# A change to a kernel

A Trainium2 kernel in Tile. Each change is traced through the code before it is run; then its result is given, and at the end why.

## The inputs

From the reference program:

~~~python
kernel_name = 'mk_seq_preln_d1_jaxref_r4_85541d'
_drawn_inputs = setup_inputs
def setup_inputs(seed: int=0):
    np.random.seed(seed)
    _w = jnp.asarray
    def _L0_attn_setup():
        import jax, jax.numpy as jnp
        import numpy as np
        B, T, D, H = (64, 128, 256, 256)
        key = jax.random.key(seed)
        k1, k2, k3 = jax.random.split(key, 3)
        scale = 0.02
        return {'x': jax.random.normal(k1, (B, T, D), dtype=jnp.float32), 'Wi': jax.random.normal(k2, (H, D), dtype=jnp.float32) * scale, 'bi': jnp.zeros((H,), dtype=jnp.float32), 'Wh': jax.random.normal(k3, (H, H), dtype=jnp.float32) * scale, 'bh': jnp.zeros((H,), dtype=jnp.float32)}
    _L0_attn_in = _L0_attn_setup()
    def _L0_ffn_setup():
        import jax, jax.numpy as jnp
        import numpy as np
        B, T, D = (4, 512, 256)
        H, DH, E, SEL = (8, 64, 5, 2)
        def _topk_mask(logits, k):
            _, idx = jax.lax.top_k(logits, k)
            return jnp.sum(jax.nn.one_hot(idx, logits.shape[-1], dtype=logits.dtype), axis=-2)
        key = jax.random.key(seed)
        ks = jax.random.split(key, 7)
        s = 0.02
        x = jax.random.normal(ks[0], (B, T, D), dtype=jnp.float32)
        Wq = jax.random.normal(ks[1], (D, H * DH), dtype=jnp.float32) * s
        Wk = jax.random.normal(ks[2], (D, H * DH), dtype=jnp.float32) * s
        Ws = jax.random.normal(ks[3], (D, H * E), dtype=jnp.float32) * s
        Wd = jax.random.normal(ks[4], (D, H * E), dtype=jnp.float32) * s
        Wv = jax.random.normal(ks[5], (E, D, DH), dtype=jnp.float32) * s
        Wo = jax.random.normal(ks[6], (E, DH, D), dtype=jnp.float32) * s
        return {'x': x, 'Wq': Wq, 'Wk': Wk, 'Ws': Ws, 'Wd': Wd, 'Wv': Wv, 'Wo': Wo}
    _L0_ffn_in = _L0_ffn_setup()
    _d = {'L0_attn_x': _L0_attn_in['x'], 'L0_attn_Wi': _L0_attn_in['Wi'], 'L0_attn_bi': _L0_attn_in['bi'], 'L0_attn_Wh': _L0_attn_in['Wh'], 'L0_attn_bh': _L0_attn_in['bh'], 'L0_ffn_Wq': _L0_ffn_in['Wq'], 'L0_ffn_Wk': _L0_ffn_in['Wk'], 'L0_ffn_Ws': _L0_ffn_in['Ws'], 'L0_ffn_Wd': _L0_ffn_in['Wd'], 'L0_ffn_Wv': _L0_ffn_in['Wv'], 'L0_ffn_Wo': _L0_ffn_in['Wo']}
    _x0 = _d['L0_attn_x']
    _d['L0_attn_x'] = jax.random.normal(jax.random.fold_in(jax.random.key(seed), 1), (2, 2048, 256), dtype=_x0.dtype)
    del _x0
    return _d
def setup_inputs(seed=0):
    import zlib
    import numpy as np
    out = dict(_drawn_inputs(seed))
    spreads = {'L0_attn_bi': (0.0, 0.1), 'L0_attn_bh': (0.0, 0.1)}
    factors = {'L0_ffn_Wq': 8.0,
     'L0_ffn_Wk': 8.0,
     'L0_ffn_Ws': 7.448,
     'L0_ffn_Wd': 5.795,
     'L0_ffn_Wv': 2.752,
     'L0_ffn_Wo': 2.773}
    for name, (base, spread) in spreads.items():
        noise = np.random.default_rng([zlib.crc32(name.encode()), seed]).standard_normal(out[name].shape)
        drawn = base * np.exp(spread * noise) if base else spread * noise
        out[name] = jnp.asarray(drawn.astype(out[name].dtype))
    for name, factor in factors.items():
        out[name] = (out[name] * factor).astype(out[name].dtype)
    return out
~~~

## The kernel

This version passes the check below. Parts that the changes do not touch are left out, as marked.

~~~python
from contextlib import ExitStack
import concourse.bass as bass
import concourse.tile as tile
from concourse import mybir
from concourse.masks import make_identity
from concourse._compat import with_exitstack
F32 = mybir.dt.float32
I32 = mybir.dt.int32
AF = mybir.ActivationFunctionType
ALU = mybir.AluOpType
AX = mybir.AxisListType
P = 128
EPS = 1e-5
PSUM = bass.MemoryType.PSUM
# ... lines 15 to 30 left out
):
    nc = tc.nc
    B, T, D = x.shape
    E, _, DH = Wv.shape
    H = Wq.shape[1] // DH
    KC = D // P
    NCH = T // P
    NP = H // 2
    QB = 512
    NQ = T // QB
    QS = QB // P
    ED = E * DH
    HE = H * E
    SCALE = float(DH) ** -0.5
    const = ctx.enter_context(tc.tile_pool(name="const", bufs=1))
    keep = ctx.enter_context(tc.tile_pool(name="keep", bufs=1))
    rw = ctx.enter_context(ExitStack())
    rconst = rw.enter_context(tc.tile_pool(name="rconst", bufs=1))
    xt = []
    for c in range(NCH):
        t = rconst.tile([P, B, D], F32, tag=f"x{c}", name=f"x{c}")
        xt.append(t)
    dram = ctx.enter_context(tc.tile_pool(name="dram", bufs=1, space=bass.MemoryType.DRAM))
    x1d = dram.tile([NCH, P, B, D], F32, name="x1d")
    xvd = dram.tile([B, NCH // 4, P, 4, DH, E], F32, name="xvd")
    def load_x(c):
        nc.sync.dma_start(
            out=xt[c], in_=x.rearrange("b (n s) d -> s n b d", s=NCH)[c]
        )
    load_x(0)
    wi = rconst.tile([P, KC, D], F32, name="wi")
    wh = rconst.tile([P, KC, D], F32, name="wh")
    bias = rconst.tile([P, 2, KC], F32, name="bias")
# ... lines 64 to 66 left out
    with nc.allow_non_contiguous_dma(reason="two columns of biases"):
        nc.scalar.dma_start(out=bias[:, 0, :], in_=bi.rearrange("(c p) -> p c", p=P))
        nc.scalar.dma_start(out=bias[:, 1, :], in_=bh.rearrange("(c p) -> p c", p=P))
    nc.vector.tensor_tensor(bsum, bias[:, 0, :], bias[:, 1, :], ALU.add)
    ident = const.tile([P, P], F32, name="ident")
    make_identity(nc, ident)
    for c in range(1, NCH):
        load_x(c)
    wsd = const.tile([P, KC, 2 * HE], F32, name="wsd")
    nc.scalar.dma_start(out=wsd[:, :, 0:HE], in_=Ws.rearrange("(c p) g -> p c g", p=P))
    nc.scalar.dma_start(out=wsd[:, :, HE:], in_=Wd.rearrange("(c p) g -> p c g", p=P))
    wq = const.tile([P, KC, H * DH], F32, name="wq")
    wk = const.tile([P, KC, H * DH], F32, name="wk")
    wv = const.tile([P, KC, E, DH], F32, name="wv")
    wo = const.tile([P, (ED + P - 1) // P, D], F32, name="wo")
    nc.sync.dma_start(out=wq, in_=Wq.rearrange("(c p) h -> p c h", p=P))
    nc.sync.dma_start(out=wk, in_=Wk.rearrange("(c p) h -> p c h", p=P))
    for kc in range(KC):
        nc.sync.dma_start(
            out=wv[:, kc], in_=Wv[:, kc * P : (kc + 1) * P, :].rearrange("e p k -> p e k")
        )
    wo_rows = Wo.rearrange("e k d -> (e k) d")
    o_chunks = [(i, min(P, ED - i)) for i in range(0, ED, P)]
    for i, (r0, n) in enumerate(o_chunks):
        nc.sync.dma_start(out=wo[0:n, i, :], in_=wo_rows[r0 : r0 + n, :])
    fold = const.tile([P, DH], F32, name="fold")
    nc.vector.tensor_tensor(fold, ident[:, 0:DH], ident[:, DH:P], ALU.add)
    ones32 = const.tile([P, 32], F32, name="ones32")
    nc.vector.memset(ones32, 1.0)
# ... lines 96 to 138 stand in the diff
    xi = rst.tile([P, KC, S, B, NS], F32, name="xi")
    hs = rst.tile([P, KC, S, B, NS], F32, name="hs")
    ends = rst.tile([P, KC, B, NS + 1], F32, name="ends")
# ... lines 142 to 155 stand in the diff
                    nc.tensor.transpose(
                        tp[:, kc, b, :], xn[:, b, kc * P : (kc + 1) * P], ident
# ... lines 158 to 163 stand in the diff
                    nc.tensor.matmul(
                        px.rearrange("p b n -> p (b n)"),
                        lhsT=wi[:, kc, mc * P : (mc + 1) * P],
                        rhs=xnT[:, kc].rearrange("p b n -> p (b n)"),
                        start=kc == 0,
                        stop=kc == KC - 1,
                    )
# ... lines 171 to 176 stand in the diff
    ) as ps_h, tc.tile_pool(name="ps_c", bufs=1, space=PSUM) as ps_c:
        def run(nm, from_zero, keep_states):
            prev = None if from_zero else (lambda kc, b: ends[:, kc, b, 0:NS])
            for s in range(S):
                dst = {}
                if keep_states:
                    h = hs[:, :, s]
                elif s == S - 1:
                    h = ends[:, :, :, 1:]
                else:
                    h = sp.tile([P, KC, B, NS], F32, tag="h", name=f"h{nm}_{s}")
                for b in range(B):
# ... lines 189 to 192 left out
                    ph = [
                        ps_h.tile([P, NS], F32, tag=f"ph{b}_{mc}", name=f"ph{nm}_{s}_{b}_{mc}")
                        for mc in range(KC)
                    ]
                    pre = sp.tile([P, KC, NS], F32, tag=f"pre{b}", name=f"pre{nm}_{s}_{b}")
                    for mc in range(KC):
# ... lines 199 to 206 left out
                        nc.vector.tensor_tensor(
                            pre[:, mc, :], ph[mc], xi[:, mc, s, b, :], ALU.add
# ... lines 209 to 214 left out
        off = sp.tile([P, KC, B, NS], F32, tag="off", bufs=1, name="off")
        nc.vector.tensor_tensor(off, hs[:, :, S - 1], ends[:, :, :, 1:], ALU.subtract)
        good = sp.tile([P, KC, B, NS], F32, tag="good", bufs=1, name="good")
        nc.vector.tensor_scalar(good, off, TOL, None, ALU.is_le)
        nc.vector.scalar_tensor_tensor(good, off, -TOL, good, ALU.is_ge, ALU.mult)
        count = sp.tile([P, 1], F32, tag="count", bufs=1, name="count")
        nc.vector.tensor_reduce(count, good.rearrange("p c b n -> p (c b n)"), AX.X, ALU.add)
        pc = ps_c.tile([1, 1], F32, tag="pc", name="pc")
        nc.tensor.matmul(pc, lhsT=count, rhs=ones, start=True, stop=True)
        again = sp.tile([1, 1], I32, tag="again", bufs=1, name="again")
        nc.vector.tensor_scalar(again, pc, float(P * N) - 0.5, None, ALU.is_lt)
        flag = nc.values_load(again[0:1, 0:1], min_val=0, max_val=1)
        with tc.If(flag > 0):
# ... lines 228 to 317 stand in the diff
    ps_s = att.enter_context(tc.tile_pool(name="ps_s", bufs=2, space=PSUM))
    ps_o = att.enter_context(tc.tile_pool(name="ps_o", bufs=2, space=PSUM))
    ps_m = att.enter_context(tc.tile_pool(name="ps_m", bufs=2, space=PSUM))
    def misc(shape, nm):
        return ps_m.tile(shape, F32, tag="m", name=nm)
    heads = [(b, h) for b in range(B) for h in range(H)]
    units = [(i, n) for i in range(len(heads)) for n in range(NQ)]
    NT = len(units) * U_T
    k_of, v_of, q_of, xq_of, y_of = {}, {}, {}, {}, {}
    ring, part_of, low_of, o_of, es_of = {}, {}, {}, {}, {}
    HC = NCH // 2
    R = 32
    def keys(i, part):
        b, h = heads[i]
        if part == 0:
# ... lines 333 to 339 stand in the diff
                nc.tensor.matmul(
                    pk[g * R : (g + 1) * R],
                    lhsT=wk[:, kc, d0 : d0 + R],
                    rhs=xc[:, kc, c0 // 2 : (c0 + HC) // 2, o, :],
                    start=kc == 0,
                    stop=kc == KC - 1,
                    tile_position=(0, g * R),
                )
        nc.scalar.copy(k_of[i][:, c0 // 2 : (c0 + HC) // 2, :], pk)
    def queries(i, part):
        b, h = heads[i]
        pq = misc([P, QB], f"pq{i}_{part}")
        for kc in range(KC):
            for g in range(4):
                n, d0 = 2 * part + g // 2, h * DH + g % 2 * R
# ... lines 355 to 361 stand in the diff
                )
        q = ap.tile([P, QB], F32, tag="q", name=f"q{i}_{part}")
        qs = ap.tile([P, QB], F32, tag="qs", name=f"qs{i}_{part}")
        nc.scalar.mul(q, pq, -SCALE)
        nc.sync.dma_start(out=qs[0:DH, :], in_=q[DH:P, :])
        nc.sync.dma_start(out=qs[DH:P, :], in_=q[0:DH, :])
        q_of[i, 2 * part] = (q, qs)
        q_of[i, 2 * part + 1] = (qs, q)
    def experts(b, c):
        if c % 4 == 0:
            xq_of["x", b] = ap.tile([P, 4, DH, E], F32, tag="xw", bufs=1, name=f"xw{b}_{c}")
        pv = misc([P, E, DH], f"pv{b}_{c}")
# ... lines 374 to 380 stand in the diff
            )
        nc.scalar.copy(xq_of["x", b][:, c % 4], pv.rearrange("p e k -> p k e"))
        if c % 4 == 3:
            nc.sync.dma_start(out=xvd[b, c // 4], in_=xq_of["x", b])
    def fetch(i, part):
        xq = ap.tile([P, 4, DH, E], F32, tag="xq", bufs=1, name=f"xq{i}_{part}")
        nc.sync.dma_start(out=xq, in_=xvd[heads[i][0], part])
        xq_of[i, part] = xq
    def mix(i, part):
# ... lines 390 to 398 stand in the diff
    def mix_sum(i, part):
        pr = xq_of.pop(("p", i, part))
        nc.vector.tensor_reduce(v_of[i][:, 4 * part : 4 * part + 4, :], pr, AX.X, ALU.add)
    def scores(t):
        i, n = units[t // HC]
        c = t % HC
        ss = ps_s.tile([P, 2, QB], F32, tag="s", name=f"s{t}")
        for g in range(4):
            for o in range(2):
                half = slice(o * DH, (o + 1) * DH)
                nc.tensor.matmul(
                    ss[g * R : (g + 1) * R, o, :],
                    lhsT=k_of[i][half, c, g * R : (g + 1) * R],
                    rhs=q_of[i, n][o][half, :],
# ... lines 413 to 417 left out
    def stage(t, ss):
        u, c = t // HC, t % HC
        if c == 0:
            part_of[u] = ap.tile([P, HC], F32, tag="part", name=f"part{u}")
        p = ap.tile([P, 2, QB], F32, tag="p", bufs=RING, name=f"p{t}")
        nc.vector.tensor_scalar(
            p, ss, 1.0, None, ALU.mult, ALU.min, accum_out=part_of[u][:, c : c + 1]
        )
        ring[t] = p
        if c == HC - 1:
            one = ap.tile([P, 1], F32, tag="one", name=f"one{u}")
            nc.vector.tensor_reduce(one, part_of.pop(u), AX.X, ALU.min)
            part_of["one", u] = one
    def turn_low(u):
        pl = misc([P, P], f"pl{u}")
        nc.tensor.transpose(pl, part_of.pop(("one", u)).to_broadcast([P, P]), ident)
        part_of["pl", u] = pl
    def spread_low(u):
        low_of[u] = ap.tile([P, 1], F32, tag="low", name=f"low{u}")
        nc.vector.tensor_reduce(low_of[u], part_of.pop(("pl", u)), AX.X, ALU.min)
    def exponential(t):
        nc.scalar.activation(ring[t], ring[t], AF.Exp, scale=-1.0, bias=low_of[t // HC])
    def add_up(t):
# ... lines 441 to 443 left out
        if c == 1:
            es_of[u] = ap.tile([P, 2, QB], F32, tag="es", name=f"es{u}")
        nc.gpsimd.tensor_tensor(
            es_of[u], ring[t], ring[t - 1] if c == 1 else es_of[u], ALU.add
        )
    def products(t):
        u, c = t // HC, t % HC
        i, _ = units[u]
        if c == 0:
            o_of[u] = ps_o.tile([P, QB], F32, tag="o", name=f"o{u}")
# ... lines 454 to 463 left out
        ring.pop(t)
    def take(u):
        os = ap.tile([P, QB], F32, tag="os", bufs=1, name=f"os{u}")
        nc.scalar.copy(os, o_of.pop(u))
        o_of["s", u] = os
    def close(u):
        i, n = units[u]
        b, h = heads[i]
        os, es = o_of.pop(("s", u)), es_of.pop(u)
        pc = misc([P, QB], f"pc{u}")
        po = pc[:, 0 : QS * DH].rearrange("p (s k) -> p s k", k=DH)
        pd = pc[:, QS * DH : QS * (DH + R)]
        pt = pc[:, QS * (DH + R) :]
        pr = pt.rearrange("p (s r) -> p s r", r=R)[:, :, 0]
        for s in range(QS):
# ... lines 479 to 481 left out
        eq = es.rearrange("p o (s g r) -> p o g s r", g=4, r=R)
        for o in range(2):
            for g in range(4):
                nc.tensor.matmul(
                    pd[g * R : (g + 1) * R, :],
                    lhsT=ones32,
                    rhs=eq[:, o, g],
                    start=o == 0,
                    stop=o == 1,
                    tile_position=(0, g * R),
                )
        nc.vector.transpose(pt, pd)
        nc.vector.tensor_scalar(
# ... lines 495 to 501 stand in the diff
        )
        if h == 0:
            y_of[b, n] = ap.tile([P, QS, E, DH], F32, tag="y", bufs=NQ, name=f"y{b}_{n}")
        y = y_of[b, n]
        my = y if h == 0 else ap.tile([P, QS, E, DH], F32, tag="pro", bufs=1, name=f"pro{u}")
        nc.vector.tensor_tensor(
            my,
            po.unsqueeze(2).to_broadcast([P, QS, E, DH]),
            mr.unsqueeze(3).to_broadcast([P, QS, E, DH]),
            ALU.mult,
        )
        o_of["p", u] = (y, my)
    def gather(u):
# ... lines 515 to 520 stand in the diff
        py = misc([P, len(o_chunks), P], f"py{b}_{c}")
        for k, (r0, m) in enumerate(o_chunks):
            nc.tensor.transpose(py[0:m, k, :], yf[:, r0 : r0 + m], ident)
        yT = ap.tile([P, len(o_chunks), P], F32, tag="yT", bufs=1, name=f"yT{b}_{c}")
        full = sum(m == P for _, m in o_chunks)
        nc.scalar.copy(yT[:, 0:full, :], py[:, 0:full, :])
        for k, (r0, m) in enumerate(o_chunks):
            if m < P:
                nc.scalar.copy(yT[0:m, k, :], py[0:m, k, :])
        z = ap.tile([P, D], F32, tag="z", name=f"z{b}_{c}")
        nc.sync.dma_start(out=z, in_=x1d[c, :, b, :])
        yT_of[b, c] = (yT, z)
    def project_out(b, c):
        yT, z = yT_of.pop((b, c))
        pz = misc([P, D], f"pz{b}_{c}")
        for k, (r0, m) in enumerate(o_chunks):
# ... lines 537 to 541 left out
                stop=k == len(o_chunks) - 1,
            )
        nc.vector.tensor_tensor(z, pz, z, ALU.add)
        nc.sync.dma_start(out=out[b].rearrange("(n s) d -> s n d", s=NCH)[c], in_=z)
    first, before, behind = {}, {}, {}
    def at(table, T, f, *a):
        table.setdefault(T, []).append(lambda: f(*a))
    H_T = NQ * U_T
    for i, (b, h) in enumerate(heads):
        T0 = i * H_T
        if i > 0:
            at(before, T0 - 2 * U_T + 1, keys, i, 0)
# ... lines 554 to 568 stand in the diff
        at(first, T1, turn_low, u)
        at(before, T1, spread_low, u)
        at(before, T1 + LAG, take, u)
        at(before, T1 + LAG + 1, close, u)
        at(behind, T1 + LAG + 2, gather, u)
        if h == H - 1:
            for s in range(QS):
                at(behind, T1 + LAG + 3 + s, turn_out, b, n * QS + s)
                at(before, T1 + LAG + 4 + s, project_out, b, n * QS + s)
    with tc.manual_schedule():
# ... lines 579 to 586 stand in the diff
            old = [t for t in (2 * (T - LAG), 2 * (T - LAG) + 1) if 0 <= t < 2 * NT]
            for t in exp:
                exponential(t)
                add_up(t)
            for t in new:
                ss = scores(t)
                stage(t, ss)
            for t in old:
                products(t)
            for f in first.pop(T, []):
                f()
            for f in before.pop(T, []):
                f()
            for f in behind.pop(T, []):
                f()
        assert not first and not before and not behind
    last = att.enter_context(tc.tile_pool(name="last", bufs=1))
    worst = last.tile([P, 1], F32, name="worst")
    nc.vector.tensor_reduce(worst, den_low, AX.X, ALU.min)
    low = last.tile([P, 1], F32, name="low_den")
    nc.vector.tensor_scalar(low, worst, TINY, None, ALU.is_le)
    pf = ps_m.tile([1, 1], F32, tag="m", name="pf")
    nc.tensor.matmul(pf, lhsT=low, rhs=unit, start=True, stop=True)
    redo = last.tile([1, 1], I32, name="redo")
    nc.vector.tensor_scalar(redo, pf, 0.5, None, ALU.is_gt)
    flag = nc.values_load(redo[0:1, 0:1], min_val=0, max_val=1)
    att.close()
    gd = dram.tile([P, NCH, B, 2 * HE], F32, name="gd")
    with tc.If(flag > 0):
        with tc.tile_pool(name="rows", bufs=1) as rows, tc.tile_pool(
            name="row2", bufs=2
# ... lines 618 to 625 stand in the diff
                    wqk = rows.tile([P, 2, KC, DH], F32, tag="wqk", name=f"wqk{b}")
                    gv = rows.tile([P, NCH, E], F32, tag="gv", name=f"gv{b}")
                    gm = rows.tile([P, NCH, E], F32, tag="gm", name=f"gm{b}")
                    for j, W in enumerate((Wq, Wk)):
                        nc.sync.dma_start(
                            out=wqk[:, j],
                            in_=W.rearrange("(c p) h -> p c h", p=P)[:, :, bass.ds(h * DH, DH)],
                        )
                    with nc.allow_non_contiguous_dma(reason="gates of one head"):
                        nc.sync.dma_start(out=gv, in_=gd[:, :, b, bass.ds(h * E, E)])
                        nc.sync.dma_start(out=gm, in_=gd[:, :, b, bass.ds(h * E + HE, E)])
                    va = rows.tile([P, NCH, DH], F32, tag="va", name=f"va{b}")
                    for part in range(4):
                        xa = rows.tile([P, 4, DH, E], F32, tag="xa", name=f"xa{b}_{part}")
                        nc.sync.dma_start(out=xa, in_=xvd[b, part])
                        pa = rows.tile([P, 4, DH, E], F32, tag="pa", name=f"pa{b}_{part}")
                        w = gv[:, 4 * part : 4 * part + 4, :]
                        nc.vector.tensor_tensor(
                            pa, xa, w.unsqueeze(2).to_broadcast([P, 4, DH, E]), ALU.mult
                        )
                        nc.vector.tensor_reduce(
                            va[:, 4 * part : 4 * part + 4, :], pa, AX.X, ALU.add
                        )
                    qk = rows.tile([DH, 2, NQ * QB], F32, tag="qk", name=f"qk{b}")
                    for j, f in enumerate((SCALE, 1.0)):
                        for n in range(NQ):
                            pj = ps_b.tile([DH, QB], F32, tag="pj", name=f"pj{b}_{j}_{n}")
                            for kc in range(KC):
# ... lines 654 to 660 stand in the diff
                            nc.scalar.mul(qk[:, j, n * QB : (n + 1) * QB], pj, f)
                    for c in range(NCH):
                        sa = ps_a.tile([P, NQ * QB], F32, tag="sa", name=f"sa{b}_{c}")
                        for n in range(NQ):
                            nc.tensor.matmul(
                                sa[:, n * QB : (n + 1) * QB],
                                lhsT=qk[:, 0, c * P : (c + 1) * P],
                                rhs=qk[:, 1, n * QB : (n + 1) * QB],
                                start=True,
                                stop=True,
                            )
                        ma = row2.tile([P, 1], F32, tag="ma", name=f"ma{b}_{c}")
                        nc.vector.tensor_reduce(ma, sa, AX.X, ALU.max)
                        na = row2.tile([P, 1], F32, tag="na", name=f"na{b}_{c}")
                        nc.vector.tensor_scalar(na, ma, -1.0, None, ALU.mult)
                        ea = row2.tile([P, NQ * QB], F32, tag="ea", name=f"ea{b}_{c}")
                        nc.scalar.activation(ea, sa, AF.Exp, bias=na)
                        da = row2.tile([P, 1], F32, tag="da", name=f"da{b}_{c}")
                        nc.vector.tensor_reduce(da, ea, AX.X, ALU.add)
                        oa = ps_a.tile([P, DH], F32, tag="oa", name=f"oa{b}_{c}")
                        for j in range(NCH):
                            pt = ps_b.tile([P, P], F32, tag="pj", name=f"pt{b}_{c}_{j}")
                            nc.tensor.transpose(pt, ea[:, j * P : (j + 1) * P], ident)
                            eT = row2.tile([P, P], F32, tag="eT", name=f"eT{b}_{c}_{j}")
                            nc.scalar.copy(eT, pt)
                            nc.tensor.matmul(
# ... lines 687 to 690 left out
                                stop=j == NCH - 1,
# ... lines 692 to 694 left out
                        mra = row2.tile([P, E], F32, tag="mra", name=f"mra{b}_{c}")
                        nc.vector.tensor_scalar(mra, gm[:, c, :], ra, None, ALU.mult)
                        pra = row2.tile([P, E, DH], F32, tag="pra", name=f"pra{b}_{c}")
                        nc.vector.tensor_tensor(
                            pra,
                            oa.unsqueeze(1).to_broadcast([P, E, DH]),
                            mra.unsqueeze(2).to_broadcast([P, E, DH]),
                            ALU.mult,
                        )
                        nc.vector.tensor_tensor(ya[:, c], ya[:, c], pra, ALU.add)
                for c in range(NCH):
# ... lines 706 to 708 left out
                    za = row2.tile([P, D], F32, tag="za", name=f"za{b}_{c}")
                    nc.sync.dma_start(out=za, in_=x1d[c, :, b, :])
                    for k, (r0, m) in enumerate(o_chunks):
                        nc.tensor.transpose(pya[0:m, k, :], yf[:, r0 : r0 + m], ident)
                        nc.scalar.copy(yTa[0:m, k, :], pya[0:m, k, :])
                    pza = ps_a.tile([P, D], F32, tag="oa", name=f"pza{b}_{c}")
                    for k, (r0, m) in enumerate(o_chunks):
# ... lines 716 to 722 left out
                    nc.vector.tensor_tensor(za, pza, za, ALU.add)
                    nc.sync.dma_start(out=out[b].rearrange("(n s) d -> s n d", s=NCH)[c], in_=za)
# ... lines 725 to 736 left out
):
# ... lines 738 to 740 left out
    ins = {
        "x": L0_attn_x,
        "WiT": np.asarray(L0_attn_Wi).T,
        "bi": L0_attn_bi,
        "WhT": np.asarray(L0_attn_Wh).T,
# ... lines 746 to 766 left out
~~~

## The check

Each version is built for the chip and then run in the instruction-level simulator with its race detector on. The run must end, and the outputs must be finite and agree with the reference within bounds. A version can fail by a data race, a semaphore race, a deadlock, NaN or inf, wrong values, a read of memory that it has not written, or a refusal by the build. The simulator fills memory that was never written with NaN and refuses most reads of bytes that still belong to an earlier tile. Tile gives a tile its slot at its first write; tiles of one tag take their slots in the order in which the code first writes them, while other ready work may be reordered; a deadlock over slots is found when the kernel is built. The race detector takes semaphore waits and drains, with what follows from them, as order. Queue order serves between TensorE's matmuls and transposes, except in the row-tile case below; on another engine it does not order a compute instruction's write after an earlier compute instruction's read, whatever the distance. It also counts as data races, when nothing orders them, two engines on one PSUM bank and 32-partition quadrant, reads included; two matmuls from different row tiles of one tiling mode into one bank and quadrant; and two Pool instructions in which different Q7 cores both read or both write the same 16 partitions, the cores being counted from each operand's start partition. A wait on an engine's compute instruction covers its earlier compute instructions. Most reads of SBUF or PSUM bytes last written under another tensor's name are refused, padding included.

## Change 1, to the kernel above

~~~diff
--- before.py
+++ after.py
@@ -96,43 +96,38 @@
     unit = const.tile([P, 1], F32, name="unit")
     nc.vector.memset(unit, 1.0)
     den_low = const.tile([P, B * H * NQ], F32, name="den_low")
-    lower = const.tile([P, E, E], F32, name="lower")
-    nc.vector.memset(lower, 0.0)
-    for e in range(1, E):
-        nc.vector.memset(lower[:, e, 0:e], 1.0)
-    xn2T = keep.tile([P, KC, B, T], F32, name="xn2T")
-    gates_all = keep.tile([P, NCH, B, 2 * HE], F32, name="gates_all")
-    gates = [gates_all[:, c] for c in range(NCH)]
-    def layer_norm(pool, dst, src, nm):
-        st = pool.tile([P, B, 6], F32, tag="ln_st", name=f"st{nm}")
-        mv = pool.tile([P, B, 2], F32, tag="ln_mv", name=f"mv{nm}")
-        for b in range(B):
-            nc.vector.bn_stats(st[:, b, :], src[:, b, :])
-            nc.vector.bn_aggr(mv[:, b, :], st[:, b, :])
-        v = pool.tile([P, B], F32, tag="ln_v", name=f"v{nm}")
-        nc.vector.tensor_scalar(v, mv[:, :, 1], EPS, None, ALU.add)
-        half = pool.tile([P, B], I32, tag="ln_i", name=f"i{nm}")
-        nc.vector.tensor_scalar(half, v.bitcast(I32), 1, None, ALU.logical_shift_right)
-        y = pool.tile([P, B], I32, tag="ln_y", name=f"y{nm}")
-        nc.vector.tensor_scalar(y, half, -1.0, float(0x5F3759DF), ALU.mult, ALU.add)
-        y = y.bitcast(F32)
-        for n in range(4):
-            a = pool.tile([P, B], F32, tag="ln_a", name=f"a{nm}_{n}")
+    xT_of = [keep.tile([P, KC, T], F32, name=f"xT{b}") for b in range(B)]
+    gates_of = [keep.tile([P, NCH, 2 * HE], F32, name=f"gates{b}") for b in range(B)]
+    gl_of = {
+        (b, k): keep.tile([P, NCH // 2, 2 * HE], F32, tag=f"gl{k}", name=f"gl{b}_{k}")
+        for b in range(B)
+        for k in range(2)
+    }
+    def stats(dst, src):
+        nc.vector.bn_stats(dst[0], src)
+        nc.vector.bn_aggr(dst[1], dst[0])
+    def roots(pool, var, n, nm):
+        got = {}
+        def begin():
+            v = pool.tile([P, n], F32, tag="rt_v", name=f"v{nm}")
+            nc.vector.tensor_scalar(v, var, EPS, None, ALU.add)
+            half = pool.tile([P, n], I32, tag="rt_i", name=f"i{nm}")
+            nc.vector.tensor_scalar(half, v.bitcast(I32), 1, None, ALU.logical_shift_right)
+            y = pool.tile([P, n], I32, tag="rt_y", name=f"y{nm}")
+            nc.vector.tensor_scalar(y, half, -1.0, float(0x5F3759DF), ALU.mult, ALU.add)
+            got["v"], got["y"] = v, y.bitcast(F32)
+        def better(k):
+            v, y = got["v"], got["y"]
+            a = pool.tile([P, n], F32, tag="rt_a", name=f"a{nm}_{k}")
             nc.vector.scalar_tensor_tensor(a, y, -0.5, y, ALU.mult, ALU.mult)
-            h = pool.tile([P, B], F32, tag="ln_h", name=f"h{nm}_{n}")
+            h = pool.tile([P, n], F32, tag="rt_h", name=f"h{nm}_{k}")
             nc.vector.tensor_tensor(h, a, v, ALU.mult)
-            z = pool.tile([P, B], F32, tag="ln_z", name=f"z{nm}_{n}")
+            z = pool.tile([P, n], F32, tag="rt_z", name=f"z{nm}_{k}")
             nc.vector.scalar_tensor_tensor(z, h, 1.5, y, ALU.add, ALU.mult)
-            y = z
-        for b in range(B):
-            nc.vector.tensor_scalar(
-                dst[:, b, :],
-                src[:, b, :],
-                mv[:, b, 0:1],
-                y[:, b : b + 1],
-                ALU.subtract,
-                ALU.mult,
-            )
+            got["y"] = z
+        return got, [begin] + [lambda k=k: better(k) for k in range(4)]
+    def offset(dst, mean, root):
+        nc.vector.scalar_tensor_tensor(dst, mean, -1.0, root, ALU.mult, ALU.mult)
     S = NCH
     NS = P
     rst = rw.enter_context(tc.tile_pool(name="rst", bufs=1))
@@ -142,14 +137,52 @@
     ones = rst.tile([P, 1], F32, name="ones")
     nc.vector.memset(ends, 0.0)
     nc.vector.memset(ones, 1.0)
+    GRP = 4
     with tc.tile_pool(name="prep", bufs=2) as pp, tc.tile_pool(
-        name="lna", bufs=3
+        name="lna", bufs=2
     ) as lnp, tc.tile_pool(name="ps_xi", bufs=4, space=PSUM) as ps_xi, tc.tile_pool(
-        name="ps_t", bufs=2, space=PSUM
-    ) as ps_t:
-        for c in range(NCH):
-            xn = pp.tile([P, B, D], F32, tag="xn", name=f"xn{c}")
-            layer_norm(lnp, xn, xt[c], f"a{c}")
+        name="ps_t", bufs=3, space=PSUM
+    ) as ps_t, tc.manual_schedule():
+        norm_of, made = {}, {}
+        def measure(g):
+            st = lnp.tile([P, GRP, B, 6], F32, tag="st", name=f"sta{g}")
+            mv = lnp.tile([P, GRP, B, 2], F32, tag="mv", name=f"mva{g}")
+            for j in range(GRP):
+                for b in range(B):
+                    stats((st[:, j, b, :], mv[:, j, b, :]), xt[g * GRP + j][:, b, :])
+            mvf = mv.rearrange("p j b t -> p (j b) t")
+            got, ops = roots(lnp, mvf[:, :, 1], GRP * B, f"a{g}")
+            for f in ops:
+                f()
+            nb = lnp.tile([P, GRP * B], F32, tag="nb", name=f"nba{g}")
+            offset(nb, mvf[:, :, 0], got["y"])
+            norm_of[g] = (mv, got["y"], nb)
+        def norm_in(c):
+            mv, r, nb = norm_of[c // GRP]
+            j = c % GRP
+            xn = pp.tile([P, B, D], F32, tag="xn", bufs=3, name=f"xn{c}")
+            for b in range(B):
+                k = j * B + b
+                if b == 0:
+                    nc.scalar.activation(
+                        xn[:, b, :],
+                        xt[c][:, b, :],
+                        AF.Identity,
+                        scale=r[:, k : k + 1],
+                        bias=nb[:, k : k + 1],
+                    )
+                else:
+                    nc.gpsimd.tensor_scalar(
+                        xn[:, b, :],
+                        xt[c][:, b, :],
+                        r[:, k : k + 1],
+                        nb[:, k : k + 1],
+                        ALU.mult,
+                        ALU.add,
+                    )
+            made[c] = xn
+        def turn_in(c):
+            xn = made.pop(c)
             tp = ps_t.tile([P, KC, B, P], F32, tag="tp", name=f"tpa{c}")
             for kc in range(KC):
                 for b in range(B):
@@ -158,6 +191,9 @@
                     )
             xnT = pp.tile([P, KC, B, P], F32, tag="xnT", name=f"xnT{c}")
             nc.vector.tensor_copy(xnT, tp)
+            made["T", c] = xnT
+        def project_in(c):
+            xnT = made.pop(("T", c))
             for mc in range(KC):
                 px = ps_xi.tile([P, B, P], F32, tag="px", name=f"px{c}_{mc}")
                 for kc in range(KC):
@@ -171,6 +207,16 @@
                 nc.scalar.activation(
                     xi[:, mc, c], px, AF.Identity, bias=bsum[:, mc : mc + 1]
                 )
+        measure(0)
+        for c in range(NCH + 2):
+            if c < NCH:
+                if c % GRP == 1 and c // GRP + 1 < NCH // GRP:
+                    measure(c // GRP + 1)
+                norm_in(c)
+            if 1 <= c < NCH + 1:
+                turn_in(c - 1)
+            if c >= 2:
+                project_in(c - 2)
     TOL = 4 * 2.0**-23
     with tc.tile_pool(name="step", bufs=3) as sp, tc.tile_pool(
         name="ps_h", bufs=1, space=PSUM
@@ -228,90 +274,108 @@
             with tc.For_i(0, NS - 2, 1):
                 nc.vector.tensor_copy(ends[:, :, :, 1:], hs[:, :, S - 1])
                 run("c", False, True)
+    base = const.tile([P, E], F32, name="base")
+    for e in range(E):
+        nc.gpsimd.memset(base[:, e : e + 1], float(E - 1 - e))
+    def choose(pool, scratch, b, c0, gl, nm):
+        G = 8 * 2 * H
+        g = gl.rearrange("p c (g e) -> p (c g) e", e=E)
+        rank = pool.tile([P, G, E], F32, tag="rank", bufs=1, name=f"rank{nm}")
+        def pair(d):
+            if d == 1:
+                nc.scalar.copy(rank, base.unsqueeze(1).to_broadcast([P, G, E]))
+            w = E - d
+            above = scratch([P, G, w], f"ge{nm}_{d}")
+            nc.vector.tensor_tensor(above, g[:, :, 0:w], g[:, :, d:], ALU.is_ge)
+            nc.vector.tensor_tensor(rank[:, :, d:], rank[:, :, d:], above, ALU.add)
+            nc.vector.tensor_tensor(rank[:, :, 0:w], rank[:, :, 0:w], above, ALU.subtract)
+        def settle():
+            sg = scratch([P, 8, HE], f"sg{nm}")
+            nc.scalar.activation(sg, gl[:, :, 0:HE], AF.Sigmoid)
+            gt = gates_of[b][:, c0 : c0 + 8, :]
+            nc.vector.tensor_scalar(
+                gt.rearrange("p c (g e) -> p (c g) e", e=E), rank, 1.5, None, ALU.is_lt
+            )
+            nc.vector.tensor_tensor(gt[:, :, 0:HE], gt[:, :, 0:HE], sg, ALU.mult)
+        return [lambda d=d: pair(d) for d in range(1, E)] + [settle]
+    HN = NCH // 2
     with tc.tile_pool(name="rnn", bufs=2) as rp, tc.tile_pool(
-        name="ln", bufs=3
-    ) as lnp, tc.tile_pool(name="ps_tb", bufs=2, space=PSUM) as ps_t, tc.tile_pool(
+        name="ln", bufs=2
+    ) as lnp, tc.tile_pool(name="ps_tb", bufs=3, space=PSUM) as ps_t, tc.tile_pool(
         name="ps_g", bufs=2, space=PSUM
-    ) as ps_g:
-        def after(c):
-            x1 = xt[c]
-            xn = rp.tile([P, B, D], F32, tag="xn2", name=f"xn2_{c}")
-            gl = rp.tile([P, B, 2 * HE], F32, tag="gl", name=f"gl{c}")
-            def residual():
-                tp = ps_t.tile([P, B, KC, P], F32, tag="tp", name=f"tpb{c}")
-                for b in range(B):
-                    for kc in range(KC):
-                        nc.tensor.transpose(
-                            tp[:, b, kc, :],
-                            hs[:, kc, c, b, :],
-                            ident,
-                        )
-                nc.vector.tensor_tensor(
-                    x1, x1, tp.rearrange("p b c d -> p b (c d)"), ALU.add
+    ) as ps_g, tc.manual_schedule():
+        mv2 = lnp.tile([P, NCH, 2], F32, tag="mv2", bufs=1, name="mv2")
+        root_of, x2_of = {}, {}
+        def residual(c):
+            tp = ps_t.tile([P, B, KC, P], F32, tag="tp", name=f"tpb{c}")
+            for b in range(B):
+                for kc in range(KC):
+                    nc.tensor.transpose(tp[:, b, kc, :], hs[:, kc, c, b, :], ident)
+            nc.vector.tensor_tensor(
+                xt[c], xt[c], tp.rearrange("p b c d -> p b (c d)"), ALU.add
+            )
+            nc.sync.dma_start(out=x1d[c], in_=xt[c])
+            st = lnp.tile([P, 6], F32, tag="st2", name=f"stb{c}")
+            stats((st, mv2[:, c, :]), xt[c][:, 0, :])
+        def root(k):
+            m = mv2[:, k * HN : (k + 1) * HN, :]
+            got, ops = roots(lnp, m[:, :, 1], HN, f"b{k}")
+            for f in ops:
+                f()
+            nb = lnp.tile([P, HN], F32, tag="nb2", name=f"nbb{k}")
+            offset(nb, m[:, :, 0], got["y"])
+            root_of[k] = (got["y"], nb)
+        def norm(c):
+            r, nb = root_of[c // HN]
+            k = c % HN
+            xn = rp.tile([P, D], F32, tag="xn2", bufs=4, name=f"xn2_{c}")
+            if c % 2:
+                nc.scalar.activation(
+                    xn, xt[c][:, 0, :], AF.Identity, scale=r[:, k : k + 1], bias=nb[:, k : k + 1]
                 )
-                nc.sync.dma_start(out=x1d[c], in_=x1)
-            def norm():
-                layer_norm(lnp, xn, x1, f"b{c}")
-            def turn():
-                tp = ps_t.tile([P, KC, B, P], F32, tag="tp", name=f"tpc{c}")
-                for kc in range(KC):
-                    for b in range(B):
-                        nc.tensor.transpose(
-                            tp[:, kc, b, :], xn[:, b, kc * P : (kc + 1) * P], ident
-                        )
-                nc.vector.tensor_copy(xn2T[:, :, :, c * P : (c + 1) * P], tp)
-            def logits():
-                pg = ps_g.tile([P, B, 2 * HE], F32, tag="pg", name=f"pg{c}")
-                for b in range(B):
-                    for kc in range(KC):
-                        nc.tensor.matmul(
-                            pg[:, b, :],
-                            lhsT=xn2T[:, kc, b, c * P : (c + 1) * P],
-                            rhs=wsd[:, kc, :],
-                            start=kc == 0,
-                            stop=kc == KC - 1,
-                        )
-                nc.vector.tensor_copy(gl, pg)
-            def choose():
-                G = B * 2 * H
-                g = gl.rearrange("p b (h e) -> p (b h) e", e=E)
-                other = g.unsqueeze(2).to_broadcast([P, G, E, E])
-                own = g.unsqueeze(3).to_broadcast([P, G, E, E])
-                gt = rp.tile([P, G, E, E], F32, tag="gt", bufs=1, name=f"gt{c}")
-                eq = rp.tile([P, G, E, E], F32, tag="eq", bufs=1, name=f"eq{c}")
-                nc.vector.tensor_tensor(gt, other, own, ALU.is_gt)
-                nc.vector.tensor_tensor(eq, other, own, ALU.is_equal)
-                eqf = eq.rearrange("p g e f -> p g (e f)")
-                nc.vector.tensor_tensor(
-                    eqf,
-                    eqf,
-                    lower.rearrange("p e f -> p (e f)").unsqueeze(1).to_broadcast([P, G, E * E]),
-                    ALU.mult,
+            else:
+                nc.gpsimd.tensor_scalar(
+                    xn, xt[c][:, 0, :], r[:, k : k + 1], nb[:, k : k + 1], ALU.mult, ALU.add
                 )
-                nc.vector.tensor_tensor(gt, gt, eq, ALU.add)
-                rank = rp.tile([P, G, E], F32, tag="rank", name=f"rank{c}")
-                nc.vector.tensor_reduce(rank, gt, AX.X, ALU.add)
-                nc.vector.tensor_scalar(
-                    gates[c].rearrange("p b (h e) -> p (b h) e", e=E),
-                    rank,
-                    1.5,
-                    None,
-                    ALU.is_lt,
+            x2_of[c] = xn
+        def turn(c):
+            xn = x2_of.pop(c)
+            tp = ps_t.tile([P, KC, P], F32, tag="tp", name=f"tpc{c}")
+            for kc in range(KC):
+                nc.tensor.transpose(tp[:, kc, :], xn[:, kc * P : (kc + 1) * P], ident)
+            nc.scalar.copy(xT_of[0][:, :, c * P : (c + 1) * P], tp)
+        def logits(c):
+            pg = ps_g.tile([P, 2 * HE], F32, tag="pg", name=f"pg{c}")
+            for kc in range(KC):
+                nc.tensor.matmul(
+                    pg,
+                    lhsT=xT_of[0][:, kc, c * P : (c + 1) * P],
+                    rhs=wsd[:, kc, :],
+                    start=kc == 0,
+                    stop=kc == KC - 1,
                 )
-                sg = rp.tile([P, B, HE], F32, tag="sg", name=f"sg{c}")
-                nc.scalar.activation(sg, gl[:, :, 0:HE], AF.Sigmoid)
-                nc.vector.tensor_tensor(
-                    gates[c][:, :, 0:HE], gates[c][:, :, 0:HE], sg, ALU.mult
-                )
-            return [residual, norm, turn, logits, choose]
+            nc.scalar.copy(gl_of[0, c // HN][:, c % HN, :], pg)
         for c in range(NCH):
-            for f in after(c):
-                f()
+            residual(c)
+            if c % HN == HN - 1:
+                root(c // HN)
+            if c >= HN:
+                norm(c - HN)
+                if c - HN >= 1:
+                    turn(c - HN - 1)
+                if c - HN >= 2:
+                    logits(c - HN - 2)
+        for c in range(NCH - HN, NCH + 2):
+            if c < NCH:
+                norm(c)
+            if c - 1 < NCH:
+                turn(c - 1)
+            logits(c - 2)
     rw.close()
     U_T = NCH // 4
     LE = U_T + 1
     LAG = U_T + 2
-    RING = 2 * (LAG + 1) + 2
+    RING = 2 * (LAG + 1) + 1
     TINY = 2.0**-60
     att = ctx.enter_context(ExitStack())
     ap = att.enter_context(tc.tile_pool(name="attn", bufs=2))
@@ -333,7 +397,7 @@
             k_of[i] = ap.tile([P, HC, P], F32, tag="k", name=f"k{i}")
         pk = misc([P, HC // 2, P], f"pk{i}_{part}")
         c0 = part * HC
-        xc = xn2T[:, :, b, :].rearrange("p k (c o n) -> p k c o n", o=2, n=P)
+        xc = xT_of[b].rearrange("p k (c o n) -> p k c o n", o=2, n=P)
         for kc in range(KC):
             for g in range(4):
                 o, d0 = g // 2, h * DH + g % 2 * R
@@ -355,7 +419,7 @@
                 nc.tensor.matmul(
                     pq[g * R : (g + 1) * R, :],
                     lhsT=wq[:, kc, d0 : d0 + R],
-                    rhs=xn2T[:, kc, b, n * QB : (n + 1) * QB],
+                    rhs=xT_of[b][:, kc, n * QB : (n + 1) * QB],
                     start=kc == 0,
                     stop=kc == KC - 1,
                     tile_position=(0, g * R),
@@ -374,7 +438,7 @@
         for kc in range(KC):
             nc.tensor.matmul(
                 pv.rearrange("p e k -> p (e k)"),
-                lhsT=xn2T[:, kc, b, c * P : (c + 1) * P],
+                lhsT=xT_of[b][:, kc, c * P : (c + 1) * P],
                 rhs=wv[:, kc].rearrange("p e k -> p (e k)"),
                 start=kc == 0,
                 stop=kc == KC - 1,
@@ -390,9 +454,10 @@
         b, h = heads[i]
         if part == 0:
             v_of[i] = ap.tile([P, NCH, DH], F32, tag="v", name=f"v{i}")
-        w = gates_all[:, 4 * part : 4 * part + 4, b, h * E : (h + 1) * E]
+        w = gates_of[b][:, 4 * part : 4 * part + 4, h * E : (h + 1) * E]
         pr = ap.tile([P, 4, DH, E], F32, tag="pr", bufs=1, name=f"pr{i}_{part}")
-        nc.vector.tensor_tensor(
+        eng = nc.vector if i > 0 else nc.gpsimd
+        eng.tensor_tensor(
             pr, xq_of.pop((i, part)), w.unsqueeze(2).to_broadcast([P, 4, DH, E]), ALU.mult
         )
         xq_of["p", i, part] = pr
@@ -495,7 +560,7 @@
             pr, pr, TINY, None, ALU.max, ALU.min, accum_out=den_low[:, u : u + 1]
         )
         nc.vector.reciprocal(pr, pr)
-        mask = gates_all[:, n * QS : (n + 1) * QS, b, HE + h * E : HE + (h + 1) * E]
+        mask = gates_of[b][:, n * QS : (n + 1) * QS, HE + h * E : HE + (h + 1) * E]
         mr = ap.tile([P, QS, E], F32, tag="mr", name=f"mr{u}")
         nc.vector.tensor_tensor(
             mr, mask, pr.unsqueeze(2).to_broadcast([P, QS, E]), ALU.mult
@@ -515,6 +580,48 @@
         y, pr = o_of.pop(("p", u))
         if y is not pr:
             nc.vector.tensor_tensor(y, y, pr, ALU.add)
+    mv2 = ap.tile([P, NCH, 2], F32, tag="mv2", bufs=1, name="mv2b")
+    later_of = {}
+    def x_fetch(c, nm):
+        xs = ap.tile([P, D], F32, tag="xs", name=f"xs{nm}{c}")
+        nc.sync.dma_start(out=xs, in_=x1d[c, :, 1, :])
+        later_of[nm, c] = xs
+    def x_stats(c):
+        st = ap.tile([P, 6], F32, tag="st2", name=f"st2_{c}")
+        stats((st, mv2[:, c, :]), later_of.pop(("m", c)))
+    root_got, root_ops = roots(ap, mv2[:, :, 1], NCH, "c")
+    def x_offset():
+        nb = ap.tile([P, NCH], F32, tag="nb2", bufs=1, name="nb2b")
+        offset(nb, mv2[:, :, 0], root_got["y"])
+        root_got["nb"] = nb
+    def x_norm(c):
+        xs = later_of.pop(("n", c))
+        xn = ap.tile([P, D], F32, tag="xn2", name=f"xn2b_{c}")
+        nc.scalar.activation(
+            xn,
+            xs,
+            AF.Identity,
+            scale=root_got["y"][:, c : c + 1],
+            bias=root_got["nb"][:, c : c + 1],
+        )
+        later_of["x", c] = xn
+    def x_turn(c):
+        xn = later_of.pop(("x", c))
+        tp = misc([P, KC, P], f"tpd{c}")
+        for kc in range(KC):
+            nc.tensor.transpose(tp[:, kc, :], xn[:, kc * P : (kc + 1) * P], ident)
+        nc.scalar.copy(xT_of[1][:, :, c * P : (c + 1) * P], tp)
+    def x_logits(c):
+        pg = misc([P, 2 * HE], f"pgb{c}")
+        for kc in range(KC):
+            nc.tensor.matmul(
+                pg,
+                lhsT=xT_of[1][:, kc, c * P : (c + 1) * P],
+                rhs=wsd[:, kc, :],
+                start=kc == 0,
+                stop=kc == KC - 1,
+            )
+        nc.scalar.copy(gl_of[1, c // HN][:, c % HN, :], pg)
     yT_of = {}
     def turn_out(b, c):
         yf = y_of[b, c // QS][:, c % QS].rearrange("p e k -> p (e k)")
@@ -554,15 +661,32 @@
             at(before, T0 - 2 * U_T + 3, queries, i, 0)
             at(before, T0 - U_T + 1, keys, i, 1)
         at(before, T0 + 1, queries, i, 1)
+        if i == 0:
+            for c in range(NCH):
+                at(behind, c // 4, experts, 0, c)
+            for j, f in enumerate(choose(ap, misc, 0, HN, gl_of[0, 1], "a1")):
+                at(before, j // 3, f)
         for part in range(4):
             T = T0 + U_T * (part - 3) if i > 0 else T0 + part
             D1 = i > 0
-            at(behind if D1 else before, T - 1 if D1 else T, fetch, i, part)
-            at(behind, T + D1, mix, i, part)
-            at(behind if D1 else before, T + 1 + D1, mix_sum, i, part)
+            at(behind, T - 1 if D1 else T + 2, fetch, i, part)
+            at(behind, T + 1 if D1 else T + 3, mix, i, part)
+            at(behind, T + 2 if D1 else T + 4, mix_sum, i, part)
         if h == H - 3 and b + 1 < B:
             for c in range(NCH):
                 at(behind, T0 + c, experts, b + 1, c)
+    for c in range(NCH):
+        at(behind, 8 + c, x_fetch, c, "m")
+        at(behind, 10 + c, x_stats, c)
+        at(behind, 30 + 2 * c, x_fetch, c, "n")
+        at(before, 32 + 2 * c, x_norm, c)
+        at(behind, 33 + 2 * c, x_turn, c)
+        at(behind, 34 + 2 * c, x_logits, c)
+    for j, f in enumerate(root_ops + [x_offset]):
+        at(behind, 27 + j // 2, f)
+    for k in range(2):
+        for j, f in enumerate(choose(ap, misc, 1, k * HN, gl_of[1, k], f"b{k}")):
+            at(behind, 51 + 16 * k + j, f)
     for u, (i, n) in enumerate(units):
         b, h = heads[i]
         T1 = (u + 1) * U_T
@@ -579,8 +703,8 @@
         keys(0, 0)
         queries(0, 0)
         keys(0, 1)
-        for c in range(NCH):
-            experts(0, c)
+        for f in choose(ap, misc, 0, 0, gl_of[0, 0], "a0"):
+            f()
         for T in range(NT + LAG + U_T + 5):
             new = [t for t in (2 * T, 2 * T + 1) if T < NT]
             exp = [t for t in (2 * (T - LE), 2 * (T - LE) + 1) if 0 <= t < 2 * NT]
@@ -618,8 +742,8 @@
         ) as row2, tc.tile_pool(name="ps_a", bufs=1, space=PSUM) as ps_a, tc.tile_pool(
             name="ps_b", bufs=2, space=PSUM
         ) as ps_b:
-            nc.sync.dma_start(out=gd, in_=gates_all)
             for b in range(B):
+                nc.sync.dma_start(out=gd[:, :, b, :], in_=gates_of[b])
                 ya = rows.tile([P, NCH, E, DH], F32, tag="ya", name=f"ya{b}")
                 nc.vector.memset(ya, 0.0)
                 with tc.For_i(0, H, 1) as h:
@@ -654,7 +778,7 @@
                                 nc.tensor.matmul(
                                     pj,
                                     lhsT=wqk[:, j, kc, :],
-                                    rhs=xn2T[:, kc, b, n * QB : (n + 1) * QB],
+                                    rhs=xT_of[b][:, kc, n * QB : (n + 1) * QB],
                                     start=kc == 0,
                                     stop=kc == KC - 1,
                                 )
~~~

### Trace

1. Hunks in order.
 - Constants: `lower`, `xn2T` and `gates_all` go; `xT_of`, `gates_of` and `gl_of` come (pool `keep`). `layer_norm` is split into `stats`, `roots` and `offset`, with tags rt_v, rt_i, rt_y, rt_a, rt_h and rt_z.
 - Prep: `lna` goes from bufs=3 to 2 and `ps_t` from 2 to 3. `tc.manual_schedule()` is added. The work becomes `measure`, `norm_in`, `turn_in` and `project_in`, skewed over c.
 - After the recurrence: `base` and `choose`; `ln` goes to bufs=2; a manual schedule over `residual`, `root`, `norm`, `turn` and `logits`.
 - `RING` falls by one.
 - Attention: operands are renamed, head 0's `mix` moves to gpsimd, and batch 1's norm, transposes, logits and gates are inserted in the timetable.
 - Redo branch: `gd` is filled per batch and its operand is renamed.

2. Shapes. B=2, T=2048, D=256, H=8, E=5, NCH=16, KC=2, NQ=4, HE=40, HC=8, U_T=4, LE=5, LAG=6, and NT=64*4=256.

3. PSUM in prep. `tp` is 2*2*128*4 = 2048 B, one bank, times 3. `px` is 1024 B padded to a bank, times 4. That makes seven banks of eight. In the second phase `tp` takes 3 banks and `pg` 2, which fits.

4. `roots` by hand with n=8. `begin` writes one tile each of rt_v, rt_i and rt_y. `better(0)` reads y from rt_y and writes z0. `better(1)` reads z0 and writes z1; `better(2)` reads z1 and writes z2; `better(3)` reads z2 and writes z3. The surviving `got["y"]` is z3, of tag rt_z. Within one call at most two rt_z tiles are live, so two slots serve a single call. rt_v needs one per call.

5. Does z3 outlive its call? Yes: `norm_of[g] = (mv, got["y"], nb)`, and `norm_in(c)` reads `r[:, k : k + 1]` for c = 4g to 4g+3. The loop runs `if c % GRP == 1 and c // GRP + 1 < NCH // GRP: measure(c // GRP + 1)` before `norm_in(c)`. So at c=1 `measure(1)` is written while `norm_in(1)`, `norm_in(2)` and `norm_in(3)` still have to read group 0's z3.

6. Slots of rt_z, with `name="lna", bufs=2`. Group 0: z0 in slot 0, z1 in slot 1, z2 in slot 0, z3 in slot 1. Group 1: z0 takes slot 0, since group 0's z2 had its last read in `better(3)`. Group 1's z1 is written by `scalar_tensor_tensor(z, h, 1.5, y, ...)` with y = group 1's z0, so slot 0 is live. Slot 1 holds group 0's z3 until `norm_in(3)`. A third slot is needed and does not exist. The mv and nb tags need only two (groups 0 and 1), so they fit.

7. Can other work move ahead and free slot 1? The phase is under `tc.manual_schedule()`. If the written order is kept as a whole, `norm_in(1)` comes after the blocked write and nothing frees the slot. If only each engine's order is kept, follow the engines. Vector is stopped inside `measure(1)`; behind it on Vector stands `nc.vector.tensor_copy(xnT, tp)` of `turn_in(0)`. ScalarE can do `norm_in(1)` and `norm_in(2)` (xn has bufs=3). Next in its order is `project_in(0)`, written at c=2, whose activation reads px. Px needs matmuls on xnT of chunk 0, which needs the Vector copy. `norm_in(3)`'s `b == 0` activation, written at c=3, stands behind that on ScalarE. So z3 is not released: Vector waits for `norm_in(3)`, ScalarE waits for px, and px waits for Vector. This is a cycle under either reading. Only a scheduler that freely reordered an engine's work, for example by pulling `norm_in(3)` ahead of `project_in(0)`, would escape it.

8. Second phase. `root(1)` is written at c=15 before `norm(7)`, which reads `root_of[0]`. Again group 0's z3, z0 and z1 of root 1 want three slots from `name="ln", bufs=2`. In a whole-program order this is stuck too. With per-engine order only, `norm(7)` is odd and on ScalarE, with only PE-fed copies and the earlier odd norms before it, so it could escape.

9. `RING` = 2*7+1 = 15. At tick T, staging 2T+1, products are done through 2(T-7)+1 = 2T-13, so 2T-12..2T+1 is 14 tiles. That fits.

10. Head 0 timetable. Experts of part p are at tick p, fetch at p+2, mix at p+3 and sum at p+4. At tick 4 `mix_sum(0,0)` is registered before `mix(0,1)`, so pr with bufs=1 works. Products of chunks 0 and 1 come at tick 6, after sum of part 0 at tick 4. `mix` on gpsimd has SBUF operands only.

11. Batch 1 timetable. Stats end at tick 25, roots run at 27..29, and norms start at 32. Turns end at 63 and logits at 64. `choose` of k=0 is at 51 (logits 7 at 48) and k=1 at 67. Experts of batch 1 start at 80 and `keys(8,0)` at 121. For xs with two slots, at tick 10 `x_stats(0)` is registered before `x_fetch(2)`, and at 32 `x_norm(0)` in `before` precedes `x_fetch(1)` in `behind`. Only one `roots` call uses `ap`, so its z3 keeps its slot unchallenged.

12. `choose`. G = 128 and `above` at d=1 is 128*4*4 = 2048 B, one bank. Each `rank` update has one PSUM input. Rank starts at 4-e, and each pair with the earlier one at least as large moves one unit, so ties favour the lower index, as `lower` did. Sigmoid times mask is as before.

13. Weighing. Arithmetic and timetables hold. The fault met first is the slot cycle on rt_z in `measure(1)`: two slots against three live tiles, with the releasing reads written later under a manual order. Slots are resolved at build time, so a deadlock there is the forecast; the doubt is how strictly the manual schedule keeps order.

Verdict before the run: it deadlocks (chance of passing: 15 in 100).

### Result

The version deadlocked.

~~~text
DeadlockException: Deadlock detected!
Tile za1_1_253 (needed by I-254, InstTensorScalarPtr from kernel.py::126) is waiting for a slot of tag 'rt_z' of pool 'lna' (bufs=2); all of that tag's slots are held by za0_3_212, za1_0_247.
If the tiles on a line above must be live at the same time, raise bufs= for their tag or give some of them another tag.
  line 887, in kernel: with tile.TileContext(nc) as tc:
~~~

## Trying a fix

Step 6 found it: za1_1_253 is group 1's z1, and za0_3_212 and za1_0_247 hold both slots. `rt_z` needs a third, which removes step 8's doubt about `root(1)` too. A like wait follows: tick 3 fetches head 1's part 0 before tick 4's `mix(0, 1)` frees the one `xq` slot.

~~~diff
--- before.py
+++ after.py
@@ -123,5 +123,5 @@
             h = pool.tile([P, n], F32, tag="rt_h", name=f"h{nm}_{k}")
             nc.vector.tensor_tensor(h, a, v, ALU.mult)
-            z = pool.tile([P, n], F32, tag="rt_z", name=f"z{nm}_{k}")
+            z = pool.tile([P, n], F32, tag="rt_z", bufs=3, name=f"z{nm}_{k}")
             nc.vector.scalar_tensor_tensor(z, h, 1.5, y, ALU.add, ALU.mult)
             got["y"] = z
@@ -668,7 +668,7 @@
                 at(before, j // 3, f)
         for part in range(4):
-            T = T0 + U_T * (part - 3) if i > 0 else T0 + part
+            T = max(T0 + U_T * (part - 3), U_T + 2) if i > 0 else T0 + part
             D1 = i > 0
-            at(behind, T - 1 if D1 else T + 2, fetch, i, part)
+            at(behind, max(T - 1, U_T + 2) if D1 else T + 2, fetch, i, part)
             at(behind, T + 1 if D1 else T + 3, mix, i, part)
             at(behind, T + 2 if D1 else T + 4, mix_sum, i, part)
~~~

Three slots hold the kept root and two iterates. Head 1's part 0 is fetched at tick 6 after `mix(0, 3)`, mixed at 7 after `mix_sum(0, 3)` and before part 1's fetch, and summed at 8, so single `xq` and `pr` slots suffice. The extra slot costs 64 bytes per partition in `attn`, where the printed tiles leave very little. That tight space, and left-out lines, are the main risk; passing is likelier than not. Chance of passing: 77 in 100.

The patched version passed the check.

The patched version passed, not run on a chip. It cures the deadlock on `rt_z`; no run tested the `xq` hunks alone, so that they were needed is not proven. They fetch head 1's part 0 at tick 6 instead of 3, mix it at 7 and sum it at 8, giving up that early prefetch. The third `rt_z` slot could instead be a tag of its own for the kept root, at the `z = pool.tile(...)` line, if `attn` had room for that tag's slots.

## Why change 1 failed

Tiles of one tag that are live together need as many slots. That follows from the message and the stated check. The same rule reaches across heads for the one-slot tags `xq` and `pr`: if the whole written order is kept, a fetch or mix of head 1 must be written after the last use of the head 0 tile that holds the slot. No run showed that second wait.

In the earlier kernel `layer_norm` read its last `ln_z` tile before returning, `lna` had `bufs=3`, and the phase had no manual schedule. Head 0's fetches ended at tick 3, with `mix(0, 3)` registered ahead of head 1's first fetch.

On a chip. The build stops while the instructions are being ordered, so no program exists and nothing reaches a chip.

The trace in hindsight. The forecast was right. Step 6 decided it; step 5 supplied the late readers. Step 13's "Arithmetic and timetables hold" goes further than step 10 shows. Step 10 followed head 0 only. For head 1, part 0, T is 4, so `fetch(1, 0)` stands at tick 3, right after `fetch(0, 1)`, on tag `xq` with `bufs=1`; `mix(0, 1)` frees that slot only at tick 4. That is a second deadlock if the manual schedule keeps the whole written order. If it keeps only each engine's order, `mix(0, 1)` on gpsimd is not behind the blocked fetch on sync and could free the slot, but `fetch(1, 0)` then holds it until `mix(1, 0)`, which on tag `pr` comes after `mix(0, 2)`, and `mix(0, 2)` needs `fetch(0, 2)`, which waits for that slot: a cycle as well. No run showed it; the patched version passed with head 1's part 0 moved. Step 8's second-phase doubt was not run alone; the third slot removes it. Step 7 found the cycle under both readings of the manual schedule, so the doubt in step 13 about its strictness had no bearing on this fault.

To carry over. When a helper's result is kept across calls under a manual schedule, count the kept tile together with the next call's temporaries in the same tag. In a timetable with a one-slot tag, check neighbouring heads against each other as well as each head alone.
